# Two-layer transformer forward pass with attention, gated FFN and routed experts

A Trainium2 kernel in raw Bass, and a series of changes to it. Each change is traced through the code, then its result is given.

The kernel runs attention twice, once causal through a latent and once with a relative-position bias, together with a gated feed-forward network and a selection, expert and combine stage. In `attention` a Python list, `STEADY`, fixes one order of work entries over 4 stages of 18 slots. The tensor, vector, scalar and GPSIMD engines each walk that list in `turns` and emit their own part of an entry, with offsets that let neighbouring batches overlap. Scores go to `a_bank`, transposed maxima and the causal layer's latent to `m_bank`, logits to the two `b_bank` banks, head outputs to `o_bank`, and the remaining products alternate between the two `misc` banks through `claim`. In its batch loop, semaphores wrapped in `Tally`, with a fixed number of increments per batch, order the hand-overs between engines.

## The inputs

The reference program's inputs, by name, type and shape:

~~~text
L0_attn_x: float32 [8, 512, 256]
L0_attn_W_DKV: float32 [256, 64]
L0_attn_W_UK: float32 [64, 256]
L0_attn_W_UV: float32 [64, 256]
L0_attn_W_UQ: float32 [256, 256]
L0_attn_W_O: float32 [256, 256]
L0_ffn_w1_w: float32 [1024, 256]
L0_ffn_w1_s: float32 [1024]
L0_ffn_w2_w: float32 [1024, 256]
L0_ffn_w2_s: float32 [1024]
L0_ffn_h1_w: float32 [1024, 1024]
L0_ffn_h1_s: float32 [1024]
L0_ffn_h2_w: float32 [1024, 1024]
L0_ffn_h2_s: float32 [1024]
L0_ffn_w3_w: float32 [256, 1024]
L0_ffn_w3_s: float32 [256]
L1_attn_Wqkv: float32 [768, 256]
L1_attn_Wout: float32 [256, 256]
L1_attn_Wpos: float32 [16, 4]
L1_attn_coeffs: float32 [4, 101]
L1_ffn_controller: float32 [256, 16, 4]
L1_ffn_f1: float32 [256, 16, 4, 64]
L1_ffn_f2: float32 [16, 4, 64, 256]
L1_ffn_bias: float32 [16, 4, 64]
~~~

## The kernel

This version passes the check below. Parts that the changes do not touch are left out, as marked.

~~~python
from contextlib import ExitStack
import numpy as np
import concourse.bass as bass
from concourse import mybir
F32 = mybir.dt.float32
F32R = mybir.dt.float32r
ALU = mybir.AluOpType
ACT = mybir.ActivationFunctionType
AX_X = mybir.AxisListType.X
P = 128
B, T, D = 8, 512, 256
KD = D // P
TT = T // P
H, HD = 16, 16
PAIRS = H // 2
QUADS = H // 4
HROWS = P // 2
LATENT = 64
HID = 1024
KH = HID // P
NE, ES, ESZ = 16, 4, 64
E = NE * ES
GROUPS = B * T // NE
RES, TAPS = 128, 101
NEG = -1.0e30
MIN_N = 256
PARTS = ((0, 1), (1, 0), (0, 0))
EPS = 1.0e-5
UW = 2 * T - P
UOFF = T - P
class Tally:
    def __init__(self, sem, per=0, grant=0, unit=1):
        self.sem, self.per, self.grant, self.unit = sem, per * unit, grant * unit, unit
    def at(self, k, i=0):
        return i * self.per + (self.grant + k * self.unit)
def consts():
# ... lines 37 to 51 left out
    tie = np.tile(np.float32(1e-6) * step, (P, T // NE)).astype(np.float32)
# ... lines 53 to 59 left out
        def _(sp):
            for tally in tallies:
                sp.sem_clear(tally.sem)
def attention(nc, tag, layer, x_d, out_d, xh_d, xl_d, xn_d, w, c):
    causal = layer == 0
    with ExitStack() as ctx:
        def sb(name, shape, dt=F32):
            return ctx.enter_context(nc.sbuf_tensor(f"{tag}_{name}", shape, dt))
        tallies = []
        def sem(name, per=0, grant=0, unit=1):
            tallies.append(Tally(ctx.enter_context(nc.semaphore(f"{tag}_{name}")), per, grant, unit))
            return tallies[-1]
# ... lines 72 to 75 left out
        KK = 1 if causal else KD
# ... lines 77 to 99 left out
        banks = [ctx.enter_context(nc.psum_tensor(f"{tag}_ps{j}", [P, T], F32)) for j in range(8)]
# ... lines 101 to 113 left out
        a_ps, a_max = sem("a_ps", 4 * H), sem("a_max", 4 * H)
        m_ps, qm_ready = sem("m_ps", PAIRS), sem("qm_ready", PAIRS)
        b_ps, p_exp, p_done = sem("b_ps", 4 * H), sem("p_exp", 4 * H), sem("p_done", 4 * H)
        pv_ps, o_copied, ot_ps = sem("pv_ps", QUADS), sem("o_copied", QUADS), sem("ot_ps", QUADS)
        inv_ready, mix_ready = sem("inv_ready", QUADS), sem("mix_ready", QUADS)
        mt_ps, mixt_ready = sem("mt_ps", KD), sem("mixt_ready", KD)
        out_ps, out_ready = sem("out_ps", 2), sem("out_ready", 2)
        flip = o_sb[:, 0:P]
        rising = [prob[:, a].rearrange("p j t -> p (j t)")[:, 0:UW] for a in range(4)]
        rising_in = [sem(f"rising_in{a}", unit=16) for a in range(4)] if not causal else None
        bias_ps, bias_ready = sem("bias_ps"), sem("bias_ready")
        held_dve, held_pool = sem("held_dve"), sem("held_pool")
        with nc.sbuf_tensor(f"{tag}_stage", [P, KD, D], F32) as stage_w, \
             nc.sbuf_tensor(f"{tag}_hi", [P, KD, D], F32R) as hi_w, nc.Block() as block:
            @block.sync
            def _(sp):
                sp.dma_start(ident[:], c["c_ident"]).then_inc(consts_in.sem, 16)
                sp.dma_start(cols[:], c["c_cols"]).then_inc(consts_in.sem, 16)
                sp.dma_start(power[:], c["c_pow"]).then_inc(consts_in.sem, 16)
                sp.dma_start(wo[:], w["wo"].rearrange("(k p) n -> p k n", p=P)).then_inc(consts_in.sem, 16)
                if causal:
                    sp.dma_start(mask[:], c["c_mask"]).then_inc(consts_in.sem, 16)
                else:
# ... lines 137 to 150 left out
            if not causal:
                @block.tensor
                def _(pe):
                    pe.wait_ge(consts_in.sem, 16 * 5)
                    for n in range(2 * H):
                        h, half = n // 2, n % 2
                        pe.wait_ge(rising_in[h % 4].sem, 16 * (h // 4 + 1))
                        if n >= 8:
                            pe.wait_ge(bias_ready.sem, n - 7)
                        pe.matmul(banks[n % 8][:, 0:UW // 2], flip, rising[h % 4][:, half * (UW // 2):(half + 1) * (UW // 2)],
                                  start=True, stop=True).then_inc(bias_ps.sem, 1)
                @block.scalar
                def _(act):
                    for n in range(2 * H):
                        h, half = n // 2, n % 2
                        act.wait_ge(bias_ps.sem, n + 1)
                        act.activation(bias[:, h, half * (UW // 2):(half + 1) * (UW // 2)], banks[n % 8][:, 0:UW // 2],
                                       ACT.Copy).then_inc(bias_ready.sem, 1)
            @block.vector
            def _(dve):
# ... lines 171 to 178 left out
                for n, (name, ap, rows) in enumerate(w["loads"]):
# ... lines 180 to 190 left out
                    for part, src in ((0, hi.bitcast(F32)), (1, raw)):
                        if name in "qk":
                            dst = wq if name == "q" else wk
                            for slot in range(3):
                                for k in range(kk):
                                    o = dst[:, part, k].rearrange("p g (a s d) -> p (g a) s d", a=2, s=4)
                                    last = dve.tensor_scalar(
                                        o[:, :, slot, :], src[:, k].rearrange("p (h d) -> p h d", d=HD),
                                        scale, None, ALU.mult)
                        elif name == "v":
                            last = dve.tensor_copy(wv[:, part], src)
                        else:
                            for twice in range(2):
                                last = dve.tensor_copy(
                                    wc[:, part, :, twice * LATENT:(twice + 1) * LATENT], src)
                    last.then_inc(w_ready.sem, 1)
                    dve.wait_ge(w_ready.sem, n + 1)
        SLOTS = 4 * TT + 2
        STEADY = []
        for s in range(QUADS):
            now, before, before2 = (0, s), ((0, s - 1) if s else (-1, QUADS - 1)), ((0, s - 2) if s > 1 else (-1, s + 2))
            after = (0, s + 1) if s + 1 < QUADS else (1, 0)
            for slot in range(SLOTS):
                if slot < 16:
                    STEADY.append(("score", 0, 16 * s + slot))
                if slot == 1:
                    STEADY.append(("maxima", before[0], 2 * before[1] + 1))
                if slot == 13:
                    STEADY.append(("maxima", 0, 2 * s))
                if slot == 1:
                    STEADY.append(("value", before2[0], TT * before2[1] + TT - 1))
                if slot in (7, 11, 15):
                    STEADY.append(("value", before[0], TT * before[1] + (7, 11, 15).index(slot)))
                if slot >= 2:
                    STEADY.append(("prob", before[0], 16 * before[1] + slot - 2))
                for kind, at in (("stack", (3, 7, 11, 14)), ("stack_top", (4, 8, 12, 15)), ("stack_low", (5, 9, 13, 16))):
                    if slot in at:
                        STEADY.append((kind, after[0], 4 * after[1] + at.index(slot)))
                if slot == 3:
                    STEADY.append(("heads_copy", before2[0], before2[1]))
                if slot == 5:
                    STEADY.append(("heads_turn", before2[0], before2[1]))
                if slot == 7:
                    STEADY.append(("heads_norm", before2[0], before2[1]))
                STEADY += {(1, 10): [("ln_stats", 1, 0)],
                           (1, 2): [("v", 0, 0), ("v", 0, 1)],
                           (1, 9): [("mix_turn", -1, 0), ("mix_turn", -1, 1)],
                           (1, 13): [("out", -1, 0), ("out", -1, 1)],
                           (1, 15): [("store", -1, 0)],
                           (2, 6): [("ln", 1, 0)],
                           (2, 16): [("x_turn", 1, 0), ("x_turn", 1, 1)],
                           (2, 17): [("x_high", 1, 0), ("x_high", 1, 1)],
                           (3, 0): [("x_low", 1, 0), ("x_low", 1, 1)],
                           (3, 1): [("latent", 1, 0)] * causal,
                           (3, 2): [("latent_top", 1, 0)] * causal,
                           (3, 3): [("latent_low", 1, 0)] * causal}.get((s, slot), [])
        LAST_READ = {"stack": s_ready, "heads_turn": mix_ready, "v": v_ready, "mix_turn": mixt_ready,
                     "out": out_ready, "x_turn": xl_ready}
        USES = [e for e in STEADY if e[0] in LAST_READ]
        assert len(USES) % 2 == 0
        def bank(kind, n):
            return misc[[(u[0], u[2]) for u in USES].index((kind, n)) % 2]
        def there(b):
            return not isinstance(b, int) or 0 <= b < B
        def turns(eng, emit):
            def turn(i):
                for kind, off, n in STEADY:
                    if there(i + off):
                        emit(kind, i + off, n, i)
            turn(-1)
            turn(0)
            with eng.Fori(1, B - 1) as i:
                turn(i)
            turn(B - 1)
            turn(B)
        def wait(eng, tally, k, b):
            value = tally.at(k, b)
            if not isinstance(value, int) or value > 0:
                eng.wait_ge(tally.sem, value)
        def hold(eng, held, tally, k, b):
            wait(eng, tally, k, b)
            if not isinstance(b, int):
                eng.sem_inc(held.sem, 1)
        def keys_of(n):
            j, a = n % 16 // 4, n % 4
            wide = max(T - j * P, MIN_N) if causal else T
            return n // 16, j, a, wide, T - wide
        with nc.Block() as block:
            @block.sync
            def _(sp):
                saves = 2 if causal else 3
                def load(b):
                    sp.dma_start(x_in[:], x_d[b].rearrange("(t p) d -> p t d", p=P)).then_inc(x_loaded.sem, 16)
                def save(b):
                    wait(sp, xh_ready, KD, b)
                    sp.dma_start(xh_d[b], xh[:].bitcast(F32)).then_inc(x_saved.sem, 16)
                    wait(sp, xl_ready, KD, b)
                    sp.dma_start(xl_d[b], xl[:].bitcast(F32)).then_inc(x_saved.sem, 16)
                    if not causal:
                        sp.dma_start(xn_d[b], xn[:]).then_inc(x_saved.sem, 16)
                    wait(sp, x_saved, saves, b)
                load(0)
                with sp.Fori(0, B - 1) as i:
                    save(i)
                    load(i + 1)
                save(B - 1)
            @block.gpsimd
            def _(pool):
                def emit(kind, b, n, i):
                    if kind == "ln_stats":
                        wait(pool, eps_done, 1, b)
                        nc.gpsimd.tensor_tensor(rstd[:], var_eps[:], power[:], ALU.pow).then_inc(rstd_ready.sem, 1)
                    if kind == "prob" and causal:
                        g, j, a, wide, q0 = keys_of(n)
                        hold(pool, held_pool, p_exp, n + 1, b)
                        blk = prob[:, a, j % 2, j * P:(j + 1) * P]
                        nc.gpsimd.affine_select(out=blk, in_=blk, compare_op=ALU.is_ge, fill=0.0, base=0,
                                                pattern=[[1, P]], channel_multiplier=-1).then_inc(p_done.sem, 1)
                turns(pool, emit)
            @block.scalar
            def _(act):
                act.sem_inc(out_saved.sem, 16)
                def emit(kind, b, n, i):
                    if kind == "x_high":
                        wait(act, xt_ps, n + 1, b)
                        act.copy(xh[:, n], bank("x_turn", n)[:]).then_inc(xh_ready.sem, 1)
                    if kind == "latent_top":
                        wait(act, c_ps, 1, b)
# ... lines 319 to 323 left out
                    if kind == "stack_top":
                        wait(act, s_ps, n + 1, b)
                        if causal and n == 0:
                            wait(act, c_ready, 1, b)
                        wait(act, s_ready, n - 1, b)
                        src = bank("stack", n)[:]
                        if n % 2 == 0:
                            act.activation(top[:, 0], src, ACT.Copy).then_inc(s_top.sem, 1)
                        else:
                            act.activation(top[:, 1], src, ACT.Identity, bias=k_one).then_inc(s_top.sem, 1)
                    if kind == "prob" and causal:
                        g, j, a, wide, q0 = keys_of(n)
                        wait(act, b_ps, n + 1, b)
                        act.activation(prob[:, a, j % 2, j * P:T], b_bank[n % 2][:, j * P - q0:wide],
                                       ACT.Exp).then_inc(p_exp.sem, 1)
                    if kind == "prob" and not causal:
                        g, j, a, wide, q0 = keys_of(n)
                        wait(act, p_exp, n + 1, b)
                        act.activation(prob[:, a, j % 2], prob[:, a, j % 2], ACT.Exp).then_inc(p_done.sem, 1)
                    if kind == "heads_copy":
                        wait(act, pv_ps, n + 1, b)
                        act.copy(o_sb[:], o_bank[:]).then_inc(o_copied.sem, 1)
                    if kind == "mix_turn":
                        wait(act, mt_ps, n + 1, b)
                        act.copy(mixt[:, n], bank(kind, n)[:]).then_inc(mixt_ready.sem, 1)
                    if kind == "out":
                        if n == 0:
# ... lines 351 to 360 left out
            def _(dve):
                def emit(kind, b, n, i):
                    if kind == "ln_stats":
# ... lines 364 to 369 left out
                        wait(dve, moments_done, TT, b)
                        dve.tensor_scalar(var_eps[:], moments[:, :, 1], EPS, None, ALU.add).then_inc(eps_done.sem, 1)
                    if kind == "ln":
                        wait(dve, rstd_ready, 1, b)
# ... lines 374 to 380 left out
                    if kind == "latent_low":
                        wait(dve, c_top, 1, b)
                        dve.scalar_tensor_tensor(cs[:], top[:, 0].bitcast(F32), c_low, m_bank[:],
                                                 ALU.mult, ALU.add).then_inc(c_ready.sem, 1)
                    if kind == "stack_low":
                        wait(dve, s_top, n + 1, b)
                        g, pr, src = n // 4, n // 2 % 2, bank("stack", n)
                        if n % 2 == 0:
                            dve.scalar_tensor_tensor(qs[:, g, pr], top[:, 0].bitcast(F32), q_low, src[:],
                                                     ALU.mult, ALU.add).then_inc(s_ready.sem, 1)
                        else:
                            for a in range(2):
# ... lines 393 to 396 left out
                    if kind == "maxima":
                        g, pr = n // 2, n % 2
                        wait(dve, m_ps, n + 1, b)
                        dve.tensor_tensor(qs[:, g, pr], m_bank[:], qs[:, g, pr].bitcast(F32), ALU.add)\
                           .then_inc(qm_ready.sem, 1)
                    if kind == "score":
                        pr, t, a = n // 8 % 2, n // 2 % 4, n % 2
                        wide = (t + 1) * P if causal else T
                        add = mask[:, T - wide:T] if causal else \
                            bias[:, 4 * (n // 16) + 2 * pr + a, UOFF - t * P:UOFF - t * P + T]
                        src = a_bank[n % 2][:, 0:wide]
                        col = a * HROWS + 3 * HD
                        hold(dve, held_dve, a_ps, n + 1, b)
                        dve.tensor_tensor_reduce(src, src, add, 1.0, 3 * NEG, ALU.add, ALU.max,
                                                 peak[:, t, pr, col:col + 1]).then_inc(a_max.sem, 1)
                    if kind == "prob" and not causal:
                        g, j, a, wide, q0 = keys_of(n)
                        wait(dve, b_ps, n + 1, b)
                        dve.tensor_tensor(prob[:, a, j % 2], b_bank[n % 2][:],
                                          bias[:, 4 * g + a, UOFF - j * P:UOFF - j * P + T],
                                          ALU.add).then_inc(p_exp.sem, 1)
                    if kind == "heads_norm":
                        wait(dve, ot_ps, n + 1, b)
                        src = bank("heads_turn", n)[:].rearrange("p (t a d) -> p t a d", t=TT, a=4)
                        dve.reciprocal(inv[:, n], src[:, :, :, HD]).then_inc(inv_ready.sem, 1)
                        wait(dve, inv_ready, n + 1, b)
                        dst = mix[:].rearrange("p t (g a d) -> p t g a d", g=QUADS, a=4)[:, :, n]
                        dve.tensor_tensor(dst, src[:, :, :, 0:HD], inv[:, n].unsqueeze(3).to_broadcast([P, TT, 4, HD]),
                                          ALU.mult).then_inc(mix_ready.sem, 1)
                turns(dve, emit)
            @block.tensor
            def _(pe):
                def claim(kind, n, i):
                    names = [(u[0], u[2]) for u in USES]
                    at = names.index((kind, n))
                    for m in range(at - 2, at - len(USES) - 1, -2):
                        before, off, k = USES[m]
                        bb = i + off - (1 if m < 0 else 0)
                        if there(bb):
                            wait(pe, LAST_READ[before], k + 1, bb)
                            break
                    return misc[at % 2]
# ... lines 439 to 442 left out
                def emit(kind, b, n, i):
# ... lines 444 to 449 left out
                    if kind == "latent":
                        wait(pe, qm_ready, PAIRS - 2, b - 1)
                        wait(pe, xl_ready, KD, b)
                        product(m_bank[:], [(wc[:, p, k], (xl if q else xh)[:, k]) for k in range(KD)
                                            for p, q in PARTS]).then_inc(c_ps.sem, 1)
                    if kind == "v":
                        out = claim(kind, n, i)
                        wait(pe, c_ready if causal else xl_ready, 1 if causal else KD, b)
                        for t in range(2 * n, 2 * n + 2):
                            o = out[:, (t % 2) * D:(t % 2 + 1) * D]
# ... lines 460 to 476 left out
                    if kind == "score":
# ... lines 478 to 482 left out
                        pe.matmul(a_bank[n % 2][:, 0:wide], qs[:, g, pr, t * P:(t + 1) * P],
                                  ks[:, g, pr, a, 0:wide], start=True, stop=True).then_inc(a_ps.sem, 1)
                    if kind == "maxima":
                        g, pr = n // 2, n % 2
                        wait(pe, a_max, 16 * g + 8 * pr + 8, b)
                        wait(pe, qm_ready, n, b)
                        if causal and n == 0:
                            wait(pe, c_ready, 1, b)
                        for t in range(TT):
                            ins = pe.transpose(m_bank[:, t * P:(t + 1) * P], peak[:, t, pr], ident[:])
                        ins.then_inc(m_ps.sem, 1)
                    if kind == "prob":
                        g, j, a, wide, q0 = keys_of(n)
                        if n % 16 == 0:
                            wait(pe, qm_ready, 2 * g + 2, b)
                        wait(pe, p_exp, n - 1, b)
                        pe.matmul(b_bank[n % 2][:, 0:wide], ks[:, g, a // 2, a % 2, j * P:(j + 1) * P],
                                  qs[:, g, a // 2, q0:T], start=True, stop=True).then_inc(b_ps.sem, 1)
                    if kind == "value":
                        g, j = n // TT, n % TT
                        if j == 0:
                            wait(pe, o_copied, g, b)
                        if n == 0:
                            wait(pe, v_ready, 2, b)
                        wait(pe, p_done, 16 * g + 4 * j + 4, b)
                        q0 = j * P if causal else 0
                        for a in range(4):
                            v0 = (j * H + 4 * g + a) * (HD + 1)
                            ins = pe.matmul(o_bank[32 * a:32 * a + 32, q0:T], vals_sb[:, v0:v0 + 32],
                                            prob[:, a, j % 2, q0:T], start=(j == 0), stop=(j == TT - 1),
                                            skip_group_check=True)
# ... lines 514 to 536 left out
def ffn(nc, x_d, attn_d, xh_d, xl_d, out_d, w, c, lo_d):
    with ExitStack() as ctx:
        def sb(name, shape, dt=F32):
            return ctx.enter_context(nc.sbuf_tensor(f"f_{name}", shape, dt))
        tallies = []
        def sem(name, per=0, grant=0, unit=1):
            tallies.append(Tally(ctx.enter_context(nc.semaphore(f"f_{name}")), per, grant, unit))
            return tallies[-1]
# ... lines 545 to 553 left out
        psum = [ctx.enter_context(nc.psum_tensor(f"f_ps{j}", [P, T], F32)) for j in range(8)]
# ... lines 555 to 558 left out
        CH = 1024
        chunks = [(m, k, o) for m in names for k in range(deep[m]) for o in range(0, wide[m], CH)]
        with nc.sbuf_tensor("f_raw", [P, 2, CH], F32) as raw, nc.sbuf_tensor("f_lo", [P, 2, CH], F32) as lo, \
             nc.sbuf_tensor("f_junk", [P, CH], F32) as junk, \
             nc.sbuf_tensor("f_peaks", [P, 2, len(chunks)], F32) as peaks, \
             nc.sbuf_tensor("f_peak", [P, 1], F32) as peak, nc.sbuf_tensor("f_any", [1, 1], F32) as top, \
             nc.Block() as block:
            @block.sync
            def _(sp):
                sp.dma_start(ident[:], c["c_ident"]).then_inc(s_in.sem, 16)
                for dst, src in ((gate_s, "w1_s"), (both_s, "w2_s"), (h1_s, "h1_s"), (h2_s, "h2_s")):
                    sp.dma_start(dst[:], w[src]).then_inc(s_in.sem, 16)
                s3 = w["w3_s"]
                sp.dma_start(out_s[:], bass.AP(s3.tensor, s3.offset, [[0, P], [1, D]])).then_inc(s_in.sem, 16)
                for n, (m, k, o) in enumerate(chunks):
                    cut = min(CH, wide[m])
                    if n >= 2:
                        sp.wait_ge(lo_done.sem, n - 1)
                    sp.dma_start(raw[:, n % 2, 0:cut], w[m + "_w"][k * P:(k + 1) * P, o:o + cut])\
                      .then_inc(loaded[n % 2].sem, 16)
            @block.scalar
            def _(act):
                for n, (m, k, o) in enumerate(chunks):
                    cut = min(CH, wide[m])
                    act.wait_ge(lo_done.sem, n + 1)
                    act.dma_start(lo_d[m][k * P:(k + 1) * P, o:o + cut], lo[:, n % 2, 0:cut])\
                       .then_inc(saved[n % 2].sem, 16)
                for j in range(2):
                    act.wait_ge(saved[j].sem, 16 * (len(chunks) // 2))
# ... lines 588 to 615 left out
            def _(pe):
                pe.wait_ge(s_in.sem, 16 * 6)
                pe.wait_ge(peak_done.sem, 1)
                pe.transpose(psum[0][0:1, 0:P], peak[:], ident[:]).then_inc(peak_ps.sem, 1)
# ... lines 620 to 638 left out
        STREAM = [(m, o) for o in range(KH) for m in ("w1", "w2")] + [("h1", o) for o in range(KH)] + \
                 [("h2", o) for o in range(KH)] + [("w3", 0)]
        with nc.Block() as block:
# ... lines 642 to 673 left out
            @block.gpsimd
            def _(pool):
                with pool.Fori(0, B) as i:
                    pool.wait_ge(x_in_s.sem, x_in_s.at(2, i))
                    pool.tensor_tensor(x_in[:], x_in[:], attn[:], ALU.add).then_inc(added.sem, 1)
                    for n in range(3 * KH):
                        layer, o = n // KH, n % KH
                        pool.wait_ge(h_hi.sem, h_hi.at(n + 1, i))
                        pool.tensor_tensor(hl[layer % 2][:, o], full[:, n % 2], hh[layer % 2][:, o].bitcast(F32),
                                           ALU.subtract).then_inc(h_lo.sem, 1)
            @block.scalar
            def _(act):
                with act.Fori(0, B) as i:
                    for o in range(KH):
                        act.wait_ge(gu_ps.sem, gu_ps.at(o + 1, i))
                        if o >= 2:
                            act.wait_ge(gate_done.sem, gate_done.at(o - 1, i))
                        act.activation(tanh[:, o % 2], gates[o % 2][:], ACT.Tanh, scale=gate_s[:, o:o + 1])\
                           .then_inc(t_done.sem, 1)
                    for n in range(KH, 3 * KH):
                        layer, o = n // KH, n % KH
                        act.wait_ge(h_ps.sem, h_ps.at(n - KH + 1, i))
                        act.wait_ge(h_lo.sem, h_lo.at(n - 1, i))
                        act.activation(full[:, n % 2], hidden[n % 2][:], ACT.Gelu,
                                       scale=(h1_s if layer == 1 else h2_s)[:, o:o + 1]).then_inc(h_full.sem, 1)
            @block.vector
            def _(dve):
                dve.sem_inc(lo_used.sem, 1)
                dve.sem_inc(out_saved.sem, 16)
                with dve.Fori(0, B) as i:
                    for n in range(3 * KH):
                        layer, o = n // KH, n % KH
                        if layer == 0:
                            dve.wait_ge(t_done.sem, t_done.at(o + 1, i))
                            dve.scalar_tensor_tensor(gated[:, o % 2], tanh[:, o % 2], 1.0, gates[o % 2][:],
                                                     ALU.add, ALU.mult).then_inc(half_gated.sem, 1)
                            dve.wait_ge(half_gated.sem, half_gated.at(o + 1, i))
                            if o >= 2:
# ... lines 712 to 719 left out
                    for m in range(2):
# ... lines 721 to 725 left out
                        dve.wait_ge(scaled.sem, scaled.at(m + 1, i))
                        dve.tensor_tensor(dst, x_in[:, 2 * m:2 * m + 2], dst, ALU.add).then_inc(out_done.sem, 1)
            @block.tensor
            def _(pe):
# ... lines 730 to 791 left out
def bias_table(nc, wpos, coeffs, ext_d, c):
    with nc.sbuf_tensor("t_wpos", list(wpos.shape), F32) as wpos_sb, nc.sbuf_tensor("t_coeffs", list(coeffs.shape), F32) as co_sb, \
         nc.sbuf_tensor("t_fir", [TAPS, 2 * T], F32) as fir, nc.sbuf_tensor("t_cw", [TAPS, H], F32) as cw, \
         nc.sbuf_tensor("t_ext", [H, 2, T], F32) as ext, nc.psum_tensor("t_ps0", [P, T], F32) as ps0, \
         nc.psum_tensor("t_ps1", [P, T], F32) as ps1, nc.semaphore("t_in") as loaded, nc.semaphore("t_cw_ps") as cw_ps, \
         nc.semaphore("t_cw_ready") as cw_ready, nc.semaphore("t_ext_ps") as ext_ps, \
         nc.semaphore("t_ext_ready") as ext_ready, nc.semaphore("t_saved") as saved, nc.Block() as block:
        @block.sync
        def _(sp):
            sp.dma_start(wpos_sb[:], wpos).then_inc(loaded, 16)
            sp.dma_start(co_sb[:], coeffs).then_inc(loaded, 16)
            sp.dma_start(fir[:], c["c_fir"]).then_inc(loaded, 16)
            sp.wait_ge(ext_ready, 2)
            sp.dma_start(ext_d, ext[:].rearrange("h a t -> h (a t)")).then_inc(saved, 16)
            sp.wait_ge(saved, 16)
        @block.tensor
        def _(pe):
            pe.wait_ge(loaded, 16 * 3)
            pe.matmul(ps0[0:TAPS, 0:H], co_sb[:], wpos_sb[:], start=True, stop=True).then_inc(cw_ps, 1)
            pe.wait_ge(cw_ready, 1)
            for n, ps in enumerate((ps0, ps1)):
                pe.matmul(ps[0:H, :], cw[:], fir[:, n * T:(n + 1) * T], start=True, stop=True).then_inc(ext_ps, 1)
        @block.vector
        def _(dve):
            dve.wait_ge(cw_ps, 1)
            dve.tensor_copy(cw[:], ps0[0:TAPS, 0:H]).then_inc(cw_ready, 1)
            for n, ps in enumerate((ps0, ps1)):
                dve.wait_ge(ext_ps, n + 1)
                dve.tensor_copy(ext[:, n], ps[0:H, :]).then_inc(ext_ready, 1)
def skewed(eng, front, back):
    front(0, 0)
    for s in range(2):
# ... lines 824 to 832 left out
def select(nc, sel, xh_d, xl_d, xn_d, pt_d, controller, c):
    with ExitStack() as ctx:
        def sb(name, shape, dt=F32):
            return ctx.enter_context(nc.sbuf_tensor(f"s_{name}", shape, dt))
        tallies = []
        def sem(name, per=0, grant=0, unit=1):
            tallies.append(Tally(ctx.enter_context(nc.semaphore(f"s_{name}")), per, grant, unit))
            return tallies[-1]
        G = P // NE
# ... lines 842 to 850 left out
        banks = [ctx.enter_context(nc.psum_tensor(f"s_ps{j}", [P, T], F32)) for j in range(8)]
# ... lines 852 to 861 left out
        sel_done = [sem("sel_done0", TT), sem("sel_done1", TT)]
        def wait(eng, tally, k, b):
            value = tally.at(k, b)
            if not isinstance(value, int) or value > 0:
                eng.wait_ge(tally.sem, value)
        def slot_wait(eng, tally, k, b, s):
            if isinstance(b, int):
                if tally.at(k, b // 2) > 0:
                    eng.wait_ge(tally.sem, tally.at(k, b // 2))
            else:
                eng.wait_ge(tally.sem, b * (tally.per // 2) + (tally.at(k) - s * (tally.per // 2)))
        with nc.Block() as block:
            @block.sync
# ... lines 875 to 892 left out
            @block.gpsimd
            def _(pool):
                def front(b, s):
                    slot_wait(pool, xn_in[s], 1, b, s)
                    wait(pool, th_ready, 1, b)
                    wait(pool, sel_ps, 2 * TT, b - 2)
                    pool.tensor_tensor(tl[:, s], xn[:, s], th[:, s].bitcast(F32), ALU.subtract).then_inc(tl_ready.sem, 1)
                skewed(pool, front, lambda b, s: None)
            @block.scalar
            def _(act):
                def front(b, s):
                    slot_wait(act, xn_in[s], 1, b, s)
                    wait(act, sel_ps, 2 * TT, b - 2)
                    act.activation(th[:, s], xn[:, s], ACT.Copy).then_inc(th_ready.sem, 1)
                def back(b, s):
                    for t in range(TT):
                        n = 2 * t + 1
                        wait(act, sel_ps, n + 1, b)
                        act.activation(sel[:, 1, :, bass.ds(b * (TT * G) + t * G, G)],
                                       sel_banks[n % 4][:].rearrange("p (g e) -> p e g", g=G), ACT.Copy)\
                           .then_inc(sel_done[1].sem, 1)
                skewed(act, front, back)
            @block.vector
            def _(dve):
# ... lines 917 to 920 left out
                def front(b, s):
                    wait(dve, best_ready, 0, b)
                    wait(dve, perm_ready, 0, b)
                    wait(dve, lg_ps, 1, b)
                    dve.tensor_tensor(logits[:], lg_bank[:], tie[:], ALU.add).then_inc(lg_ready.sem, 1)
                    wait(dve, lg_ready, 1, b)
                    grouped = logits[:].rearrange("p (g j) -> p g j", j=NE)
# ... lines 928 to 979 left out
def experts(nc, sel, inter_d, f1, f2, bias, c):
    with ExitStack() as ctx:
        def sb(name, shape, dt=F32):
            return ctx.enter_context(nc.sbuf_tensor(f"e_{name}", shape, dt))
        tallies = []
        def sem(name, per=0, grant=0, unit=1):
            tallies.append(Tally(ctx.enter_context(nc.semaphore(f"e_{name}")), per, grant, unit))
            return tallies[-1]
        def slots(name, per):
            return [sem(f"{name}{s}", per, unit=16) for s in range(2)]
        R, GH, TURNS = 2, GROUPS // P, E // 4
# ... lines 991 to 994 left out
        banks = [ctx.enter_context(nc.psum_tensor(f"e_ps{j}", [P, T], F32)) for j in range(8)]
# ... lines 996 to 1001 left out
        def at(tally, k, i, s, back=0):
            return i * (2 * tally.per) + ((s - back) * tally.per + k * tally.unit)
        def wait(eng, tally, value):
            if not isinstance(value, int) or value > 0:
                eng.wait_ge(tally.sem, value)
        def loop(eng, body):
            for s in range(2):
                body(0, s)
# ... lines 1010 to 1012 left out
        with nc.Block() as block:
            @block.sync
            def _(sp):
                sp.dma_start(bias_sb[:], bias).then_inc(bias_in.sem, 16)
                sp.wait_ge(zeroed.sem, 1)
                def body(i, s):
                    m = i * 2 + s
                    wait(sp, in_ps, at(in_ps, R, i, s, 2))
                    sp.dma_start(w1[:, s], f1[:, bass.ds(m * (R * P), R * P)].rearrange("(k p) n -> p k n", p=P))\
                      .then_inc(w1_in[s].sem, 16)
                    wait(sp, out_ps, at(out_ps, GH * R, i, s, 2))
                    src = f2[bass.ds(m * (R * P), R * P)].rearrange("(j a f) d -> a f j d", a=2, f=ESZ)
                    for a in range(2):
                        sp.dma_start(w2[a * ESZ:(a + 1) * ESZ, s, :, a], src[a]).then_inc(w2_in[s].sem, 16)
                loop(sp, body)
            @block.gpsimd
            def _(pool):
                def body(i, s):
                    m = i * 2 + s
                    for gh in range(GH):
                        wait(pool, staged[gh], at(staged[gh], R, i, s))
                        pool.dma_start(inter_d[gh * P:(gh + 1) * P, bass.ds(m * (2 * R), 2 * R)],
                                       stage[:, s, gh].rearrange("p j (a d) -> p (j a) d", a=2)).then_inc(saved[s].sem, 16)
                loop(pool, body)
                for s in range(2):
                    pool.wait_ge(saved[s].sem, saved[s].at(GH, TURNS // 2 - 1))
            @block.scalar
            def _(act):
                act.wait_ge(bias_in.sem, 16)
                def body(i, s):
                    m = i * 2 + s
                    for j in range(R):
                        wait(act, in_ps, at(in_ps, j + 1, i, s))
                        wait(act, out_ps, at(out_ps, GH * (j - 1), i, s))
                        for a in range(2):
                            act.activation(inner[a * ESZ:(a + 1) * ESZ, j % 2],
                                           in_banks[j % 2][0:ESZ, a * GROUPS:(a + 1) * GROUPS], ACT.Relu,
                                           bias=bias_sb[:, bass.ds(m * (2 * R) + (2 * j + a), 1)]).then_inc(inner_ready.sem, 1)
                        if j == 0:
                            wait(act, saved[s], saved[s].at(0, i))
                        wait(act, out_ps, at(out_ps, GH * j + 1, i, s))
                        act.activation(stage[:, s, 0, j], out_banks[j % 2 * 2][:], ACT.Copy).then_inc(staged[0].sem, 1)
                loop(act, body)
            @block.vector
            def _(dve):
                dve.memset(w2[:], 0.0).then_inc(zeroed.sem, 1)
                def body(i, s):
                    for j in range(R):
                        if j == 0:
                            wait(dve, saved[s], saved[s].at(0, i))
                        wait(dve, out_ps, at(out_ps, GH * j + 2, i, s))
                        dve.tensor_copy(stage[:, s, 1, j], out_banks[j % 2 * 2 + 1][:]).then_inc(staged[1].sem, 1)
                loop(dve, body)
# ... lines 1066 to 1089 left out
def combine(nc, inter_d, pt_d, x_d, attn_d, out_d):
    with ExitStack() as ctx:
        def sb(name, shape, dt=F32):
            return ctx.enter_context(nc.sbuf_tensor(f"c_{name}", shape, dt))
        tallies = []
        def sem(name, per=0, grant=0, unit=1):
            tallies.append(Tally(ctx.enter_context(nc.semaphore(f"c_{name}")), per, grant, unit))
            return tallies[-1]
        C = 4
# ... lines 1099 to 1101 left out
        banks = [ctx.enter_context(nc.psum_tensor(f"c_ps{j}", [P, T], F32)) for j in range(TT)]
# ... lines 1103 to 1106 left out
        def at(tally, k, i, s, back=0):
            return i * (2 * tally.per) + ((s - back) * tally.per + k * tally.unit)
        def wait(eng, tally, value):
            if not isinstance(value, int) or value > 0:
                eng.wait_ge(tally.sem, value)
        def loop(eng, body):
            for s in range(2):
                body(0, s)
# ... lines 1115 to 1117 left out
        with nc.Block() as block:
            @block.sync
            def _(sp):
                def body(i, s):
                    b = i * 2 + s
                    wait(sp, moe_ps, at(moe_ps, TT, i, s, 2))
                    sp.dma_start(picks[:, s], pt_d[b]).then_inc(in_s[s].sem, 16)
                    wait(sp, summed, at(summed, TT, i, s, 2))
                    for dst, src in ((x_in, x_d), (attn, attn_d)):
                        sp.dma_start(dst[:, s], src[b].rearrange("(t p) d -> p t d", p=P)).then_inc(in_s[s].sem, 16)
                    src = inter_d[bass.ds(b * (T // NE), T // NE)].rearrange("(t c g) e d -> t (g e) c d", t=TT, c=C)
                    for t in range(TT):
                        wait(sp, moe_ps, at(moe_ps, t + 1, i, s, 1))
                        sp.dma_start(rows[:, t], src[t]).then_inc(rows_in[t].sem, 16)
                loop(sp, body)
            @block.gpsimd
            def _(pool):
                def body(i, s):
                    wait(pool, in_s[s], in_s[s].at(3, i))
                    pool.tensor_tensor(x_in[:, s], x_in[:, s], attn[:, s], ALU.add).then_inc(added.sem, 1)
                loop(pool, body)
            @block.scalar
            def _(act):
                def body(i, s):
                    wait(act, summed, at(summed, TT, i, s))
                    act.dma_start(out_d[i * 2 + s].rearrange("(t p) d -> p t d", p=P), out_sb[:, s])\
                       .then_inc(saved[s].sem, 16)
                loop(act, body)
                for s in range(2):
                    act.wait_ge(saved[s].sem, saved[s].at(1, B // 2 - 1))
            @block.vector
            def _(dve):
                def body(i, s):
                    wait(dve, saved[s], saved[s].at(0, i))
                    wait(dve, added, at(added, 1, i, s))
                    for t in range(TT):
                        wait(dve, moe_ps, at(moe_ps, t + 1, i, s))
                        dve.tensor_tensor(out_sb[:, s, t], banks[t][:, 0:D], x_in[:, s, t], ALU.add).then_inc(summed.sem, 1)
                loop(dve, body)
            @block.tensor
            def _(pe):
                def body(i, s):
                    wait(pe, in_s[s], in_s[s].at(3, i))
                    for t in range(TT):
                        wait(pe, rows_in[t], at(rows_in[t], 1, i, s))
                        wait(pe, summed, at(summed, t + 1, i, s, 1))
                        for g in range(C):
                            at32 = t * P + 32 * g
                            ins = pe.matmul(banks[t][32 * g:32 * g + 32, 0:D], picks[:, s, at32:at32 + 32], rows[:, t, g],
                                            start=True, stop=True, skip_group_check=True)
                        ins.then_inc(moe_ps.sem, 1)
                loop(pe, body)
_INS = ["L0_attn_x", "L0_attn_W_DKV", "L0_attn_W_UK", "L0_attn_W_UV", "L0_attn_W_UQ", "L0_attn_W_O",
# ... lines 1171 to 1173 left out
_TRANSPOSED = {"L0_ffn_w1_w", "L0_ffn_w2_w", "L0_ffn_h1_w", "L0_ffn_h2_w", "L0_ffn_w3_w", "L1_attn_Wqkv",
               "L1_attn_Wout", "L1_attn_Wpos", "L1_ffn_bias"}
_FLAT = {"L1_ffn_controller": (D, E), "L1_ffn_f1": (D, E * ESZ), "L1_ffn_f2": (E * ESZ, D), "L1_ffn_bias": (E, ESZ)}
_BY_TILE = {"L0_ffn_w1_s", "L0_ffn_w2_s", "L0_ffn_h1_s", "L0_ffn_h2_s"}
def program(nc, a, out, c):
    def scratch(name, shape, dt=F32):
        return nc.dram_tensor(name, shape, dt, kind=SCRATCH).ap()
# ... lines 1181 to 1192 left out
    def place1(name, stage, ap):
        return [(stage[:, :, 0:D], ap.rearrange("(k p) n -> p k n", p=P))]
# ... lines 1195 to 1203 left out
    with nc.sbuf_tensor("sel", [P, KD, E, GROUPS], F32) as sel:
# ... lines 1205 to 1207 left out
SCRATCH = "Internal"
def kernel(**inputs):
# ... lines 1210 to 1221 left out
    for name, x in arrays.items():
        ap = nc.dram_tensor(name, x.shape, mybir.dt.from_np(x.dtype), kind="ExternalInput").ap()
        (cs if name.startswith("c_") else aps)[name.removeprefix("in_")] = ap
    out = nc.dram_tensor("out", (B, T, D), F32, kind="ExternalOutput").ap()
# ... lines 1226 to 1229 left out
~~~

## The check

Each version is built for the chip and then run in the instruction-level simulator with its race detector on. The run must end, and the outputs must be finite and agree with the reference within bounds. A version can fail by a data race (a PSUM bank conflict among them), a semaphore race, a deadlock, NaN or inf, wrong values, a read of memory that it has not written, or a refusal by the build. The simulator fills memory that was never written with NaN and refuses most reads of bytes that still belong to an earlier tile.

## Change 1, to the kernel above

~~~diff
--- before.py
+++ after.py
@@ -207,6 +207,7 @@
                     dve.wait_ge(w_ready.sem, n + 1)
         SLOTS = 4 * TT + 2
         STEADY = []
+        LAG = 1 if causal else 2
         for s in range(QUADS):
             now, before, before2 = (0, s), ((0, s - 1) if s else (-1, QUADS - 1)), ((0, s - 2) if s > 1 else (-1, s + 2))
             after = (0, s + 1) if s + 1 < QUADS else (1, 0)
@@ -226,15 +227,14 @@
                 for kind, at in (("stack", (3, 7, 11, 14)), ("stack_top", (4, 8, 12, 15)), ("stack_low", (5, 9, 13, 16))):
                     if slot in at:
                         STEADY.append((kind, after[0], 4 * after[1] + at.index(slot)))
-                if slot == 3:
+                if slot == 4:
                     STEADY.append(("heads_copy", before2[0], before2[1]))
-                if slot == 5:
+                if slot == 6:
                     STEADY.append(("heads_turn", before2[0], before2[1]))
-                if slot == 7:
+                if slot == 8:
                     STEADY.append(("heads_norm", before2[0], before2[1]))
-                STEADY += {(1, 10): [("ln_stats", 1, 0)],
-                           (1, 2): [("v", 0, 0), ("v", 0, 1)],
-                           (1, 9): [("mix_turn", -1, 0), ("mix_turn", -1, 1)],
+                STEADY += {(1, 5): [("v", 0, 0), ("v", 0, 1)],
+                           (1, 10): [("mix_turn", -1, 0), ("mix_turn", -1, 1), ("ln_stats", 1, 0)],
                            (1, 13): [("out", -1, 0), ("out", -1, 1)],
                            (1, 15): [("store", -1, 0)],
                            (2, 6): [("ln", 1, 0)],
~~~

The change defines LAG, moves heads_copy, heads_turn and heads_norm one slot later, moves v to slot 5, and puts mix_turn at slot 10. Two things are to be checked: whether each claim of a misc bank in the new USES order waits on its previous reader without a cycle, and whether v overwrites vals_sb only after the previous batch's last value matmuls.

`USES` has 28 entries, and `claim` waits on the reader of the use two indices back, or of the nearest earlier use of that bank when that one's batch does not exist. In stage 1 stack 8 has index 5, v 0 and v 1 have 6 and 7, heads_turn 3 has 8, stack 9 has 9, and the two mix_turn entries have 10 and 11. So v 0 waits for stack_low 7 (stage 0, slot 16), and v 1 for stack_low 8, which slot 5 appends ahead of v. heads_turn 3 (slot 6) and stack 9 (slot 7) wait for the v copies of slot 5. mix_turn 0 and 1 (slot 10) wait for heads_norm 3 (slot 8) and stack_low 9 (slot 9). Each awaited reader stands earlier in the list that all engines walk, so the claims form no cycle.

The previous batch's value 15 stands at slot 1 of stage 1, and v at slot 5. The Trainium skill (TensorE: Matmul & The Clock Gate) states that matmuls complete in program order, so v's product follows the last reads of `vals_sb`. The copy counted by `v_ready` takes that product. The new batch's value 0, at slot 7, waits `wait(pe, v_ready, 2, b)`.

Verdict: it passes the check.

Result: the version passed the check.

## Change 2, on top of change 1

~~~diff
--- before.py
+++ after.py
@@ -122,6 +122,8 @@
         rising = [prob[:, a].rearrange("p j t -> p (j t)")[:, 0:UW] for a in range(4)]
         rising_in = [sem(f"rising_in{a}", unit=16) for a in range(4)] if not causal else None
         bias_ps, bias_ready = sem("bias_ps"), sem("bias_ready")
+        p_add = [sem(f"p_add{m}", 2 * H) for m in range(2)]
+        p_copied = sem("p_copied", 2 * H)
         held_dve, held_pool = sem("held_dve"), sem("held_pool")
         with nc.sbuf_tensor(f"{tag}_stage", [P, KD, D], F32) as stage_w, \
              nc.sbuf_tensor(f"{tag}_hi", [P, KD, D], F32R) as hi_w, nc.Block() as block:
@@ -216,14 +218,19 @@
                     STEADY.append(("score", 0, 16 * s + slot))
                 if slot == 1:
                     STEADY.append(("maxima", before[0], 2 * before[1] + 1))
-                if slot == 13:
+                if slot == 11:
                     STEADY.append(("maxima", 0, 2 * s))
-                if slot == 1:
+                if slot == 3:
                     STEADY.append(("value", before2[0], TT * before2[1] + TT - 1))
-                if slot in (7, 11, 15):
-                    STEADY.append(("value", before[0], TT * before[1] + (7, 11, 15).index(slot)))
+                if slot in (9, 13, 17):
+                    STEADY.append(("value", before[0], TT * before[1] + (9, 13, 17).index(slot)))
                 if slot >= 2:
                     STEADY.append(("prob", before[0], 16 * before[1] + slot - 2))
+                n = slot - 2 - LAG
+                if n >= 0:
+                    STEADY.append(("prob_exp", before[0], 16 * before[1] + n))
+                elif n + SLOTS < 16:
+                    STEADY.append(("prob_exp", before2[0], 16 * before2[1] + n + SLOTS))
                 for kind, at in (("stack", (3, 7, 11, 14)), ("stack_top", (4, 8, 12, 15)), ("stack_low", (5, 9, 13, 16))):
                     if slot in at:
                         STEADY.append((kind, after[0], 4 * after[1] + at.index(slot)))
@@ -275,6 +282,10 @@
             j, a = n % 16 // 4, n % 4
             wide = max(T - j * P, MIN_N) if causal else T
             return n // 16, j, a, wide, T - wide
+        def add_bias(eng, b, n, src):
+            g, j, a, wide, q0 = keys_of(n)
+            eng.tensor_tensor(prob[:, a, j % 2], src, bias[:, 4 * g + a, UOFF - j * P:UOFF - j * P + T],
+                              ALU.add).then_inc(p_add[n % 2].sem, 1)
         with nc.Block() as block:
             @block.sync
             def _(sp):
@@ -306,6 +317,10 @@
                         blk = prob[:, a, j % 2, j * P:(j + 1) * P]
                         nc.gpsimd.affine_select(out=blk, in_=blk, compare_op=ALU.is_ge, fill=0.0, base=0,
                                                 pattern=[[1, P]], channel_multiplier=-1).then_inc(p_done.sem, 1)
+                    if kind == "prob" and not causal and n % 2:
+                        g, j, a, wide, q0 = keys_of(n)
+                        wait(pool, p_copied, n // 2 + 1, b)
+                        add_bias(pool, b, n, prob[:, a, j % 2])
                 turns(pool, emit)
             @block.scalar
             def _(act):
@@ -331,14 +346,18 @@
                             act.activation(top[:, 0], src, ACT.Copy).then_inc(s_top.sem, 1)
                         else:
                             act.activation(top[:, 1], src, ACT.Identity, bias=k_one).then_inc(s_top.sem, 1)
-                    if kind == "prob" and causal:
+                    if kind == "prob_exp" and causal:
                         g, j, a, wide, q0 = keys_of(n)
                         wait(act, b_ps, n + 1, b)
                         act.activation(prob[:, a, j % 2, j * P:T], b_bank[n % 2][:, j * P - q0:wide],
                                        ACT.Exp).then_inc(p_exp.sem, 1)
-                    if kind == "prob" and not causal:
+                    if kind == "prob" and not causal and n % 2:
                         g, j, a, wide, q0 = keys_of(n)
-                        wait(act, p_exp, n + 1, b)
+                        wait(act, b_ps, n + 1, b)
+                        act.activation(prob[:, a, j % 2], b_bank[1][:], ACT.Copy).then_inc(p_copied.sem, 1)
+                    if kind == "prob_exp" and not causal:
+                        g, j, a, wide, q0 = keys_of(n)
+                        wait(act, p_add[n % 2], n // 2 + 1, b)
                         act.activation(prob[:, a, j % 2], prob[:, a, j % 2], ACT.Exp).then_inc(p_done.sem, 1)
                     if kind == "heads_copy":
                         wait(act, pv_ps, n + 1, b)
@@ -409,12 +428,9 @@
                         hold(dve, held_dve, a_ps, n + 1, b)
                         dve.tensor_tensor_reduce(src, src, add, 1.0, 3 * NEG, ALU.add, ALU.max,
                                                  peak[:, t, pr, col:col + 1]).then_inc(a_max.sem, 1)
-                    if kind == "prob" and not causal:
-                        g, j, a, wide, q0 = keys_of(n)
+                    if kind == "prob" and not causal and n % 2 == 0:
                         wait(dve, b_ps, n + 1, b)
-                        dve.tensor_tensor(prob[:, a, j % 2], b_bank[n % 2][:],
-                                          bias[:, 4 * g + a, UOFF - j * P:UOFF - j * P + T],
-                                          ALU.add).then_inc(p_exp.sem, 1)
+                        add_bias(dve, b, n, b_bank[0][:])
                     if kind == "heads_norm":
                         wait(dve, ot_ps, n + 1, b)
                         src = bank("heads_turn", n)[:].rearrange("p (t a d) -> p t a d", t=TT, a=4)
@@ -494,8 +510,13 @@
                     if kind == "prob":
                         g, j, a, wide, q0 = keys_of(n)
                         if n % 16 == 0:
+                            wait(pe, qm_ready, 2 * g + 1, b)
+                        if n % 16 == 2:
                             wait(pe, qm_ready, 2 * g + 2, b)
-                        wait(pe, p_exp, n - 1, b)
+                        if causal:
+                            wait(pe, p_exp, n - 1, b)
+                        else:
+                            wait(pe, p_copied if n % 2 else p_add[0], n // 2, b)
                         pe.matmul(b_bank[n % 2][:, 0:wide], ks[:, g, a // 2, a % 2, j * P:(j + 1) * P],
                                   qs[:, g, a // 2, q0:T], start=True, stop=True).then_inc(b_ps.sem, 1)
                     if kind == "value":
~~~

The change moves the exponentials to prob_exp entries, shares the non-causal bias add between two engines through p_add and p_copied, and reschedules value and maxima. Two things are to be checked: whether each prob matmul overwrites b_bank only after its last reader has finished, and whether prob[:, a, j % 2] is rewritten only after the value matmuls that read it.

`b_bank[n % 2]` was last filled by prob n-2. In the causal layer its reader is the exponential, and `wait(pe, p_exp, n - 1, b)` covers exponentials 0 to n-2. Otherwise the even bank is read by the vector engine's add and the odd bank by the scalar copy. Each has its own tally of 32 per batch, and a wait for `n // 2` covers that parity up to n-2. GPSIMD's add for odd n works in place in `prob` and raises `p_add[1]`, which no matmul waits for. Every prob matmul therefore follows its bank's last reader. In each group of four probs the first two read pair 0 of `qs` and the last two pair 1, so the waits for `qm_ready` 2g+1 and then 2g+2 still precede the reads.

Prob n sits at slot n % 16 + 2 and reuses the buffer of n-8. Every first writer of the buffer waits for `b_ps` n+1. Value j sits at slot 9+4j, with j = 3 at slot 3 of the next stage, and the refilling prob at slots 10, 14, and 2 and 6 of the next stage, always later on the tensor engine. By the Trainium skill (TensorE: Matmul & The Clock Gate) matmuls complete in program order, so `b_ps` n+1 proves the reads finished. Value j waits for prob_exp 4j+3 (in the causal layer through GPSIMD's `affine_select`), at slot 4j+6 or 4j+7, which precedes it, so this wait closes no cycle.

Verdict: it passes the check.

Result: the version passed the check.

## Change 3, on top of change 2

~~~diff
--- before.py
+++ after.py
@@ -346,7 +346,7 @@
                             act.activation(top[:, 0], src, ACT.Copy).then_inc(s_top.sem, 1)
                         else:
                             act.activation(top[:, 1], src, ACT.Identity, bias=k_one).then_inc(s_top.sem, 1)
-                    if kind == "prob_exp" and causal:
+                    if kind == "prob" and causal:
                         g, j, a, wide, q0 = keys_of(n)
                         wait(act, b_ps, n + 1, b)
                         act.activation(prob[:, a, j % 2, j * P:T], b_bank[n % 2][:, j * P - q0:wide],
~~~

The change emits the causal exponential on the scalar engine at the prob entries of STEADY, where it was emitted at prob_exp. Two things are to be checked: whether the scalar engine's new order leaves no cycle among b_ps, p_exp and p_done, and whether each causal block of prob is exponentiated exactly once before affine_select and the value matmuls use it.

The scalar engine's exponential n now sits at slot n % 16 + 2, beside the tensor engine's prob n. It waits for `b_ps` n+1, which that matmul raises. The matmul waits for `p_exp` n-1, hence for exponential n-2 at an earlier entry. GPSIMD's prob n waits for `p_exp` n+1, raised at the same entry. Value j, at slot 9+4j, waits for `p_done` 16g+4j+4, whose last increment belongs to slot 4j+5; for j = 3 these are slot 3 of the next stage and slot 17. Each of these waits looks back or along one entry from matmul to exponential to `affine_select`, so no circle closes.

Slots 2 to 17 append 16 prob entries per quad, 64 per batch, matching the 64 of `p_exp`. The remaining prob_exp branch requires `not causal`, so each block is exponentiated once. It writes `j * P:T`, `affine_select` masks its first 128 columns afterwards, and the value matmuls read the same range after `p_done`. A buffer's refill waits for a prob matmul issued after the old value matmuls, and the Trainium skill (TensorE: Matmul & The Clock Gate) has matmuls complete in program order.

Verdict: it passes the check.

Result: the version passed the check.
